# A change to a kernel

A Trainium2 kernel in raw Bass for eight cores. Each change is traced through the code before it is run; then its result is given, and at the end why.

## The inputs

From the reference program:

~~~python
kernel_name = 'mk_hybrid_d2_jaxref_r8_7bf472'
~~~

The reference program's inputs, by name, type and shape, before any split over the cores:

~~~text
L0_attn_a_hidden_states: float32 [4, 512, 256]
L0_attn_a_in_proj_w: float32 [512, 256]
L0_attn_a_gate_proj_w: float32 [512, 256]
L0_attn_a_out_proj_w: float32 [256, 512]
L0_attn_a_conv_weight: float32 [512, 4]
L0_attn_a_conv_bias: float32 [512]
L0_attn_a_dt_w: float32 [8, 64]
L0_attn_a_dt_b: float32 [8]
L0_attn_a_A_log: float32 [8, 64]
L0_attn_a_B: float32 [8, 64]
L0_attn_a_C: float32 [8, 64]
L0_attn_a_D: float32 [8, 64]
L0_attn_b_Wq: float32 [256, 256]
L0_attn_b_Wk: float32 [64, 256]
L0_attn_b_Wv: float32 [64, 256]
L0_attn_b_memory: float32 [64, 64]
L0_attn_b_memory_norm: float32 [64, 1]
L0_attn_b_memory_weight: float32 [1]
L0_ffn_SU_ug: float32 [256]
L0_ffn_SU_dp: float32 [1024]
L0_ffn_Wscale_ug: float32 [2048]
L0_ffn_Wscale_dp: float32 [256]
L0_ffn_W_up: float32 [1024, 256]
L0_ffn_W_gate: float32 [1024, 256]
L0_ffn_W_down: float32 [256, 1024]
L1_attn_a_W_c: float32 [256, 64]
L1_attn_a_b_c: float32 [64]
L1_attn_a_W_d: float32 [64, 768]
L1_attn_a_b_d: float32 [768]
L1_attn_a_W_o: float32 [256, 256]
L1_attn_a_b_o: float32 [256]
L1_attn_b_w_attn: float32 [256, 288]
L1_attn_b_w_out: float32 [256, 256]
L1_ffn_ln1_w: float32 [256]
L1_ffn_ln2_w: float32 [256]
L1_ffn_Wq: float32 [256, 256]
L1_ffn_Wk: float32 [256, 256]
L1_ffn_Wv: float32 [256, 256]
L1_ffn_Wo: float32 [256, 256]
L1_ffn_A: float32 [256, 16]
L1_ffn_B: float32 [16, 1024]
L1_ffn_W_in_base: float32 [1024, 256]
L1_ffn_W_up_base: float32 [1024, 256]
L1_ffn_W_down: float32 [256, 1024]
~~~

## The kernel

This version passes the check below. Parts that the changes do not touch are left out, as marked.

~~~python
from contextlib import ExitStack
import concourse.bass as bass
from concourse import mybir
P = 128
F32 = mybir.dt.float32
BF16 = mybir.dt.bfloat16
ALU = mybir.AluOpType
ACT = mybir.ActivationFunctionType
AX = mybir.AxisListType
CORES = 8
SEQS, T, D = 4, 512, 256
SHARERS = CORES // SEQS
TT = T // P
HALVES = 2
H = T // HALVES
HT = H // P
# ... lines 17 to 25 left out
HEADS = 16
QUADS = HEADS // 4
VW = 17
# ... lines 29 to 39 left out
LAST = len(MIXED) - 1
ATTENTION = ("local", "latent", "modulated", "shared")
ATTENDING = [l for l, kind in enumerate(MIXED) if kind in ATTENTION]
# ... lines 43 to 49 left out
    def at(self, key):
        return self.sem, self.values.get(key, 1)
# ... lines 52 to 56 left out
    def wait_free(self, pe):
        if self.last:
            pe.wait_ge((self.act if self.last == "act" else self.dve).sem, self.fills[self.last])
# ... lines 60 to 65 left out
def kind_of(l):
    return MIXED[l]
def hidden_stages(l, s):
    return [("hid", l, s, j) for j in range(FP)] + [("down", l, s), ("added", l, s)]
def front(l, s):
    kind = MIXED[l]
    parts = [(l, s, "k"), (l, s, "q")]
    stages = [("c", l, s)] if kind == "latent" else []
    if l == LAST:
        parts = [(l, s, "k")] + [(l, 0, "q")] * (s == HALVES - 1)
        stages = [("nT_own",)] * (s == HALVES - 1)
    for name in ("projection", "rest", "second", "parted"):
        stages += [(name, *p) for p in parts]
    stages.append(("values", l, s))
    return stages
def onward(l, s):
    kind = MIXED[l]
    stages = [("hT", l, s), ("out", l, s)] if kind in ("latent", "shared") else []
    if kind == "modulated":
        stages = [("hT", l, s), ("rank", l, s)] + hidden_stages(l, s)
    for l2 in range(l + 1, len(MIXED)):
        stages += [("stats", l2, s), ("norm", l2, s)]
        if MIXED[l2] == "modulated":
            stages.append(("rms", l2, s))
        stages.append(("nT", l2, s))
        if MIXED[l2] != "ffn":
# ... lines 92 to 97 stand in the diff
def weight(stage, weights):
    return weights.get(stage[0], 0.8)
def merged(first, second, lag, weights=DELAY, apart=False):
    out, a, b = [], 0.0, float(lag)
    first, second = list(first), list(second)
    while first or second:
        if first and (a <= b or not second):
            a, some = a + weight(first[0], weights), first
        else:
            b, some = b + weight(second[0], weights), second
        out.append(some.pop(0))
        if out[-1][0] == "down" and not apart:
            out.append(some.pop(0))
    return out
ORDER = [(l, s, g, i) for l in ATTENDING for s in range(1 if l == LAST else HALVES)
         for g in range(2 if MIXED[l] == "local" else 1) for i in range(4 * QUADS)]
FIRST = {(l, s, g): n for n, (l, s, g, i) in enumerate(ORDER) if i == 0}
QUAD_LIST = [(*o[:3], o[3] // 4) for o in ORDER if o[3] % 4 == 3]
GROUPS = [[(2, 0), (2, 1)], [(4, 0), (4, 1), (5, 0)], [(5, 1)], [(6, 0), (6, 1)], [(7, 0)]]
SPANS = []
for _g in GROUPS:
    _n = [n for n, o in enumerate(ORDER) if o[:2] in _g]
    SPANS.append((_n[0], _n[-1] + 1))
def span(n):
    return next((a, b) for a, b in SPANS if a <= n < b)
def in_span(n, m):
# ... lines 124 to 127 left out
def make_plan():
    plan = [(name, 0, s) for s in range(HALVES) for name in ("stats", "norm")]
    plan += [("nT", 0, s) for s in range(HALVES)] + [("ssm", 0)]
    plan += merged(onward(0, 0), onward(0, 1), 10, apart=True)
    later = {}
    gaps = {}
    def spread_out(stages, a, b, weights=WORK):
        total = sum(weight(x, weights) for x in stages)
        done = 0.0
        for x in stages:
            gaps.setdefault(a + min(int(done / total * (b - a)), b - a - 1), []).append(x)
            done += weight(x, weights)
    def cut(l, s, n):
        stages = onward(l, s)
        return stages[:n], stages[n:]
    for i in range(ELU_PARTS):
        gaps.setdefault(2 * (FIRST[2, 0, 0] + 2 + i), []).append(("elu", 2, 1, i))
    gaps.setdefault(2 * (FIRST[2, 0, 0] + 3 + ELU_PARTS), []).extend([("memory", 2, 1), ("remembered", 2, 1), ("fetch_small",)])
    for n in range(3 * DK):
        gaps.setdefault(2 * (FIRST[2, 0, 0] + 17 + 3 * n), []).append(("scale_mod", n))
    early, late2 = cut(2, 0, 3)
    spread_out(early, 2 * (FIRST[2, 1, 0] + 2), 2 * (FIRST[2, 1, 0] + 16))
    spread_out(onward(4, 0), 2 * (FIRST[4, 1, 0] + 2), 2 * (FIRST[5, 0, 0] - LEAD))
    early, late4 = cut(4, 1, 6)
    spread_out(early, 2 * (FIRST[5, 0, 0] + 2), 2 * (FIRST[5, 0, 0] + 14))
    between, late5 = cut(5, 0, 8)
    early, late5 = late5[:3], late5[3:]
    spread_out(early, 2 * (FIRST[5, 1, 0] + 2), 2 * (FIRST[5, 1, 0] + 14))
    early6, late6 = cut(6, 0, 6)
    spread_out(early6, 2 * (FIRST[6, 1, 0] + 2), 2 * (FIRST[6, 1, 0] + 14))
    after = {0: merged(late2, onward(2, 1), 7), 1: merged(late4, between, 0),
             2: merged(late5, onward(5, 1), 4),
             3: merged(late6, onward(6, 1), 4),
             4: [("hT", LAST, 0), ("rank", LAST, 0)] + hidden_stages(LAST, 0) + [("store",)]}
    for g, (a, b) in enumerate(SPANS):
        if g == 0:
            plan += [("elu", 2, 0, i) for i in range(ELU_PARTS)] + [("memory", 2, 0)]
        plan += [("early", n) for n in range(a, a + SPLIT) if split(n)]
        plan += [("ahead", n) for n in range(a, a + LEAD)] + [("remembered", 2, 0)] * (g == 0)
        for n in range(a, b):
# ... lines 168 to 174 stand in the diff
        return args[0]
    if name == "step" and in_span(args[0], args[0] + LEAD):
        return args[0] + LEAD
    return None
def peaks_at(stage):
    name, *args = stage
    if name not in ("ahead", "step_on"):
        return None
    m = args[0] + (LEAD if name == "step_on" else 0)
    a, b = span(args[0])
    if m % 4 == 0 and a < m <= b:
        return m // 4 - 1
    return None
def turned_at(stage):
    name, *args = stage
    if name == "last_quad":
        return args[0] // 4
    if name == "step_on":
        m = args[0] - 1
        if m > span(args[0])[0] and m % 4 == 0:
            return m // 4 - 1
    return None
def make_ring():
    ring, drained = {}, [-3, -2, -1]
    def take(key, at, until):
        i = drained.index(min(drained))
        assert drained[i] < at and key not in ring
        ring[key], drained[i] = i, until
    for n, stage in enumerate(PLAN):
        name, *args = stage
        m, at = rows_of(stage), 10 * n
        if m is not None:
            for t in range(HT):
                take(("rows", m, t), at + t, at + t)
        if name == "early":
            for t in range(HT):
                take(("early", *args, t), at + t, at + t)
        if name == "projection" and MIXED[args[0]] != "shared":
            take((name, *args), at + 2, 10 * PLAN.index(("rest", *args)))
        if name in ("nT", "hT", "c", "values", "out", "rank", "nT_own"):
# ... lines 215 to 220 stand in the diff
            take(("turned", turned_at(stage)), at + 4, at + 4)
    return ring
RING = make_ring()
HIDS = {stage[1:]: n for n, stage in enumerate([x for x in PLAN if x[0] == "hid"])}
def real(n):
    l, s, g, i = ORDER[n]
    return l != 5 or i % TT < HT * (s + 1)
def last_tile(l, s):
    return HT * (s + 1) - 1 if l == 5 else TT - 1
def first_query(l, s, kt):
    if l == 5:
        return max(0, kt - HT * s) * P
    return kt // 2 * P if l == LAST else 0
def last_key(l, s, t):
    if l == 5:
        return (HT * s + t + 1) * P
    return 2 * (t + 1) * P if l == LAST else T
def head_of_keys(kind, h):
    return {"local": h % 8, "shared": 0}.get(kind, h)
def build(nc, d, out, values):
    with ExitStack() as ctx:
        def sb(name, shape, dt=F32):
            return ctx.enter_context(nc.sbuf_tensor(name, shape, dt))
        def signal(name):
            return Signal(ctx.enter_context(nc.semaphore(name)), values.setdefault(name, {}))
        def bank(name, shape):
# ... lines 247 to 250 left out
            for k in shape[1:]:
                n *= k
            v = region[0:shape[0], at:at + n]
            if len(shape) == 3:
                v = v.rearrange("p (a b) -> p a b", a=shape[1])
            elif len(shape) == 4:
                v = v.rearrange("p (a b c) -> p a b c", a=shape[1], b=shape[2])
            return v, at + n
        ident = sb("ident", [P, P])
        ident_b = sb("ident_b", [P, P], BF16)
        causal = sb("causal", [P, 2, P], BF16)
        own_mask = sb("own_mask", [P, 2, 2, P], BF16)
        own_w = sb("own_w", [P, 2])
        conv_w = sb("conv_w", [P, CT, TAPS])
        ssm_vec = sb("ssm_vec", [P, 5, CT])
        decay = sb("decay", [P, CT])
        dt_w = sb("dt_w", [P, CT, SSM_HEADS])
        dt_b = sb("dt_b", [SSM_HEADS, 1])
        ff_sign = sb("ff_sign", [P, DK + FJ])
        mem_w = sb("mem_w", [P, 2])
        lat_c = sb("lat_c", [P, DK, P])
        lat_cb = sb("lat_cb", [P, 1])
        lat_rot = sb("lat_rot", [P, T])
        lat_d = sb("lat_d", [P, 3 * D])
        lat_db = sb("lat_db", [P, 2 * DK])
        lat_o = sb("lat_o", [P, DK, D])
        mod_a = sb("mod_a", [P, DK, RANK])
# ... lines 278 to 283 stand in the diff
            v, at = cut(wide[:, i, :], 0, [P, DK, FF])
            up_w.append(v)
            v, at = cut(wide[:, i, :], at, [P, DK, FF])
            gate_w.append(v)
            v, at = cut(wide[:, i, :], at, [P, FJ, D])
            down_w.append(v)
        small = sb("small", [P, 4490])
        ssm_in, at = cut(small, 0, [P, DK, INNER])
        ssm_gate, at = cut(small, at, [P, DK, INNER])
        ssm_out, at = cut(small, at, [P, CT, D])
        loc_q, at = cut(small, at, [P, DK, D])
        loc_kv, at = cut(small, at, [P, DK, 2, 64])
        loc_mem, at = cut(small, at, [P, DK, 4 * 65])
        mod_qkv, at = cut(small, 0, [P, DK, 3 * D])
        mod_b, at = cut(small, at, [RANK, FF])
        lat_vb, at = cut(small, at, [P, D])
        lat_ob, at = cut(small, at, [P, D])
        sh_q, at = cut(wide[:, 0, :], 0, [P, DK, 2, D])
        sh_o, at = cut(wide[:, 0, :], at, [P, DK, D])
        sh_k, at = cut(wide[:, 0, :], at, [P, DK, 2, P])
        sh_v, at = cut(wide[:, 0, :], at, [P, DK, 16])
        sh_rot, at = cut(wide[:, 0, :], at, [P, 2, T])
        x_own, at = cut(wide[:, 0, :], at, [P, HT, D])
        nrm_own, at = cut(wide[:, 0, :], at, [P, HT, D])
        nT_own, at = cut(wide[:, 0, :], at, [P, DK, H])
        modT, at = cut(wide[:, 0, :], at, [RANK, H])
        rankT, at = cut(wide[:, 0, :], at, [RANK, HALVES, H])
        x = sb("x", [P, TT, D])
        nrm = sb("nrm", [P, TT, D])
        nT = sb("nT", [P, DK, T])
# ... lines 314 to 320 left out
        values_ = [sb(f"values{i}", [P, TT, HEADS, VW]) for i in range(2)]
# ... lines 322 to 332 left out
        probs = sb("probs", [P, 2, 4, H])
# ... lines 334 to 337 left out
        oT = sb("oT", [P, 2, H])
# ... lines 339 to 348 left out
        sx, at = cut(q_all, 0, [P, CT, T])
        sg, at = cut(q_all, at, [P, CT, T])
        sa, at = cut(q_all, at, [P, 2, T])
        su, at = cut(q_all, at, [P, 2, T])
        comb, at = cut(q_all, at, [P, CT, T])
# ... lines 354 to 358 left out
        stage_ug, at = cut(k_all, 0, [P, 2, DK * FF])
        stage_ug = stage_ug.rearrange("p w (k f) -> p w k f", k=DK)
        stage_down, at = cut(k_all, at, [P, FJ, D])
        stage_wo, at = cut(k_all, at, [P, DK, D])
        had, at = cut(k_all, at, [P, P])
        ff_out, at = cut(k_all, at, [P, 1, D])
        ff_scale = probs[:, :, :, :].rearrange("p a b t -> p (a b t)").rearrange("p (w f) -> p w f", w=2)
        score = [bank(f"score{i}", [P, 2, T]) for i in range(2)]
        single = [bank(f"row{i}", [P, T]) for i in range(3)]
# ... lines 368 to 389 left out
        stacked = [{w: signal(f"stacked_{w}{s}") for w in "qk"} for s in range(HALVES)]
        pool_stacked = signal("pool_stacked")
        peak_in = [signal(f"peak_in{i}") for i in range(2)]
        ones_ready = signal("ones_ready")
        joined = signal("joined")
        peak_parts = signal("peak_parts")
        pv_done = signal("pv_done")
        sigma_in = signal("sigma_in")
        sigma_act = signal("sigma_act")
        sigma_ready = signal("sigma_ready")
        silu_done = signal("silu_done")
        mod_done = signal("mod_done")
        conv_tap = signal("conv_tap")
        skipped = signal("skipped")
        conv_out = signal("conv_out")
        ssm_x = signal("ssm_x")
        ssm_dve = signal("ssm_dve")
        ssm_act = signal("ssm_act")
        dt_ready = signal("dt_ready")
        decays = signal("decays")
        comb_ready = signal("comb_ready")
        dve_link = signal("dve_link")
        pool_link = signal("pool_link")
        butterfly = signal("butterfly")
        scaled = signal("scaled")
        folded = signal("folded")
        oa_ready = signal("oa_ready")
# ... lines 417 to 422 stand in the diff
            return slice(HT * s, HT * s + HT)
        def tokens(s):
            return slice(H * s, H * s + H)
        def by_half(b):
            return b.t[:, :].rearrange("p (c t) -> p c t", c=2)
        def keys_of(l):
            return k_stack[ATTENDING.index(l) % 2]
        def queries(l, s, g):
            return q_pairs[s][:, HEADS * g:HEADS * g + HEADS, :] if MIXED[l] == "local" else q_alone[s]
        def values_at(l):
            return values_[ATTENDING.index(l) % 2]
        def part_of(s, what):
            return 2 * s + (what == "k")
        def elu_input(l, what):
            return MIXED[l] == "local" and what == "q"
        def rest_at(l, s, what):
            if MIXED[l] == "shared" or elu_input(l, what):
                return rest_ready.at((l, s, what))
            return ring("projection", l, s, what).dve.at(("proj", l, s, what))
        def rows_in(l, what):
            return 64 if MIXED[l] == "local" and what == "k" else P
        def columns_in(l, what):
            return H if what == "k" and MIXED[l] in ("local", "shared") else 2 * H
        def stack(engine, l, s, what, level):
            kind, n = MIXED[l], part_of(s, what)
            if level:
                engine.wait_ge(*(second_part if level == 1 else part_ready).at((l, s, what)))
# ... lines 450 to 455 left out
            if kind == "local" and level == 0:
                engine.wait_ge(*ones_ready.at((l, s, "zeros" if what == "q" else "k")))
            for r, term in enumerate(TERMS8 if kind == "local" else TERMS16):
# ... lines 459 to 461 left out
                rows = slice(r * w, (r + 1) * w)
                src = part[0:rows_in(l, what), n, level, 0:columns_in(l, what)]
                if what == "k" and kind in ("local", "shared"):
                    dst = keys_of(l)[rows, 0:8, tokens(s)]
                elif what == "k":
                    dst = keys_of(l)[rows, :, tokens(s)]
                elif kind == "local":
                    dst = q_pairs[s][rows, :, :]
                else:
                    dst = q_alone[s][rows, :, :]
                sig = pool_stacked if on_pool(s, what, level) else stacked[s][what]
                engine.dma_start(dst, src).then_inc(*sig.next(l, 16))
# ... lines 474 to 480 left out
        with nc.Block() as block:
            @block.tensor
            def _(pe):
                def product(dst, pairs):
                    for i, (w, v) in enumerate(pairs):
                        last = nc.tensor.matmul(dst, w, v, start=i == 0, stop=i == len(pairs) - 1)
# ... lines 487 to 493 left out
                def nT_(l, s):
                    if l == 0 and s == 0:
                        pe.wait_ge(*ident_in.at("ident"))
                    b = ring("nT", l, s)
                    b.wait_free(pe)
                    pe.wait_ge(*nrm_ready.at((l, s)))
                    to_channels(b, nrm, HT * s).then_inc(*b.fill(("nT", l, s), "act"))
# ... lines 501 to 511 left out
                def latent_c(l, s):
                    b = ring("c", l, s)
                    pe.wait_ge(*resident.at("all"))
                    pe.wait_ge(*ring("nT", l, s).act.at(("nT", l, s)))
                    b.wait_free(pe)
                    product(b.t[:, 0:H], [(lat_c[:, k, :], nT[:, k, tokens(s)]) for k in range(DK)])\
                        .then_inc(*b.fill(("c", l, s), "dve"))
                def projection(l, s, what):
# ... lines 520 to 525 left out
                    src, cols = (nT_own, slice(0, H)) if own else (nT, tokens(s))
# ... lines 527 to 530 left out
                    else:
                        pe.wait_ge(*ring("nT", l, s).act.at(("nT", l, s)))
                    if kind == "shared":
                        b, w = score[1], sh_q if what == "q" else sh_k
                        b.wait_free(pe)
                        for r in range(2):
                            for c in range(DK if what == "q" else 1):
                                last = product(b.t[:, r, c * H:c * H + H],
# ... lines 539 to 543 left out
                    for c in range(DK):
                        o = (what == "k") * D + c * P
                        dst = by_half(b)[:, c, :]
# ... lines 547 to 550 left out
                        elif kind == "local":
                            last = product(dst, [(loc_q[:, k, c * P:c * P + P], src[:, k, cols]) for k in range(DK)])
                        elif kind == "latent":
                            last = product(dst, [(lat_d[:, o:o + P], rotated[:, cols])])
                        else:
                            last = product(dst, [(mod_qkv[:, k, o:o + P], src[:, k, cols]) for k in range(DK)])
                    last.then_inc(*b.fill(("proj", l, s, what), "act" if elu_input(l, what) else "dve"))
                def values_of(l, s):
# ... lines 559 to 561 left out
                    for t in range(HT):
                        ts = slice((HT * s + t) * P, (HT * s + t + 1) * P)
                        dst = by_half(b)[:, t, :]
                        if kind == "local":
                            last = product(dst[:, 0:64], [(nT[:, k, ts], loc_kv[:, k, 1, :]) for k in range(DK)])
                        elif kind == "latent":
                            last = product(dst, [(rotated[:, ts], lat_d[:, 2 * D:])])
                        elif kind == "shared":
                            last = product(dst[:, 0:16], [(nT[:, k, ts], sh_v[:, k, :]) for k in range(DK)])
                        else:
                            last = product(dst, [(nT[:, k, ts], mod_qkv[:, k, 2 * D:]) for k in range(DK)])
                    last.then_inc(*b.fill(("v", l, s), "dve" if kind == "latent" else "act"))
                def memory(l, s):
                    pe.wait_ge(*sigma_ready.at((l, s)))
                    b = score[1]
# ... lines 577 to 580 left out
                def row_scores(m, t):
# ... lines 582 to 587 left out
                    b = ring("rows", m, t)
                    k0, keys = H if split(m) else 0, last_key(l, s, t)
# ... lines 590 to 599 left out
                    last.then_inc(*b.fill(("rows", m, t), "dve"))
                def early_scores(m):
# ... lines 602 to 605 left out
                    for t in range(HT):
                        b = ring("early", m, t)
                        b.wait_free(pe)
                        nc.tensor.matmul(b.t[:, 0:H], queries(l, s, g)[0:STACK, h, t * P:t * P + P],
                                         keys_of(l)[0:STACK, head_of_keys(MIXED[l], h), 0:H], start=True, stop=True)\
                            .then_inc(*b.fill(("early", m, t), "dve"))
                def turn_peaks(q):
# ... lines 613 to 617 left out
                    for t in range(HT):
                        pe.wait_ge(*ring("rows", m, t).dve.at(("rows", m, t)))
                    nc.tensor.transpose(b.t[0:4 * HT, 0:P], peaks[:, q % 2, :, :].rearrange("p h t -> p (h t)"),
                                        ident[:, :]).then_inc(*b.fill(("peaks", q), "act"))
                def scores(n):
# ... lines 623 to 630 left out
                    b = score[n % 2]
# ... lines 632 to 643 left out
                def values_product(n):
# ... lines 645 to 655 left out
                    pe.wait_ge(*score[n % 2].act.at(("exp", n)))
                    for c in range(4):
                        hk = head_of_keys(kind, 4 * j + c)
                        last = nc.tensor.matmul(b.t[32 * c:32 * c + VW, q0:H], values_at(l)[:, kt, hk, :],
# ... lines 660 to 670 left out
                def out_product(l, s):
# ... lines 672 to 675 left out
                    for t in range(HT):
                        ts = slice((HT * s + t) * P, (HT * s + t + 1) * P)
                        last = product(by_half(b)[:, t, :], [(hT[:, k, ts], w[:, k, :]) for k in range(DK)])
                    last.then_inc(*b.fill(("out", l, s), "dve"))
                def mlp_input(l, s):
                    return (nT_own, slice(0, H)) if l == LAST else (nT, tokens(s))
                def rank(l, s):
# ... lines 683 to 686 left out
                    product(b.t[0:RANK, H:2 * H], [(mod_a[:, k, :], src[:, k, cols]) for k in range(DK)])
                    pe.wait_ge(*ring("hT", l, s).act.at(("hT", l, s)))
                    product(b.t[0:RANK, 0:H], [(mod_oa[:, k, :], hT[:, k, tokens(s)]) for k in range(DK)])\
                        .then_inc(*b.fill(("rank", l, s), "dve"))
                def hid(l, s, j):
# ... lines 692 to 694 left out
                    if j == 0:
# ... lines 696 to 698 left out
                        else:
                            pe.wait_ge(*folded.at("ug"))
                            pe.wait_ge(*ring("nT", l, s).act.at(("nT", l, s)))
                    b = score[HIDS[l, s, j] % 2]
                    b.wait_free(pe)
                    for c in range(2):
                        o = slice((2 * j + c) * P, (2 * j + c + 1) * P)
                        ts = slice(c * H, c * H + H)
                        terms = [(gate_w[i][:, k, o], src[:, k, cols]) for k in range(DK)]
                        if kind == "modulated":
                            terms.append((mod_b[:, o], rankT[:, s, :]))
# ... lines 710 to 712 left out
                def down(l, s):
# ... lines 714 to 718 left out
                    for t in range(HT):
                        for j in range(FJ):
                            if t == 0 and j % 2 == 0:
                                pe.wait_ge(*score[HIDS[l, s, j // 2] % 2].dve.at(("hid", l, s, j // 2)))
# ... lines 723 to 725 left out
                def fold_wide(w, k):
                    b, src = score[1], (up_w, gate_w)[w][0]
# ... lines 728 to 732 left out
                def fold_down(i):
                    b = score[1]
# ... lines 735 to 741 left out
                def wo_a():
                    b = single[2]
# ... lines 744 to 749 left out
                def ssm(l):
                    pe.wait_ge(*ssm_w_in.at("all"))
                    for s in range(HALVES):
                        pe.wait_ge(*ring("nT", l, s).act.at(("nT", l, s)))
                    for c in range(CT):
                        b = single[(c + 2) % 3]
                        b.wait_free(pe)
                        product(b.t[:, :], [(ssm_in[:, k, c * P:c * P + P], nT[:, k, :]) for k in range(DK)])\
                            .then_inc(*b.fill(("ssm_x", c), "act"))
                    for c in range(CT):
                        b = score[c // 2]
                        if c % 2 == 0:
                            b.wait_free(pe)
                        last = product(b.t[:, c % 2, :], [(ssm_gate[:, k, c * P:c * P + P], nT[:, k, :]) for k in range(DK)])
# ... lines 764 to 766 left out
                    b = single[2]
# ... lines 768 to 775 left out
                    pe.wait_ge(*dt_ready.at(l))
                    out_bank = score[0]
                    def to_heads(c):
                        b = single[c % 2]
                        b.wait_free(pe)
                        nc.tensor.matmul(b.t[:, :], spread[:, c, :], dt8, start=True, stop=True)\
                            .then_inc(*b.fill(("dtc", c), "dve"))
                    def to_out(c):
                        if c == 0:
                            out_bank.wait_free(pe)
                        pe.wait_ge(*comb_ready.at(c))
                        for t in range(TT):
                            last = nc.tensor.matmul(out_bank.t[:, t // 2, t % 2 * D:t % 2 * D + D], comb[:, c, t * P:t * P + P],
                                                    ssm_out[:, c, :], start=c == 0 and t % 2 == 0, stop=c == CT - 1 and t % 2 == 1)
                        if c == CT - 1:
                            last.then_inc(*out_bank.fill(("out", l), "dve"))
                    for c in range(CT):
                        to_heads(c)
                        if c == 2:
                            wo_a()
                        if c >= 2:
                            to_out(c - 2)
                        if c in (1, 2):
                            fold_wide(*folds[c])
                    to_out(CT - 2)
                    fold_wide(*folds[CT - 1])
# ... lines 802 to 809 stand in the diff
                            scores(args[0])
                        if m is not None:
                            row_scores(m, 0)
                            row_scores(m, 1)
                    if name in ("step_on", "last_quad"):
                        n = args[0] - (name == "step_on")
                        if (name == "last_quad" or in_span(args[0], n)) and real(n):
                            values_product(n)
                    if peaks_at(stage) is not None:
                        turn_peaks(peaks_at(stage))
                    if turned_at(stage) is not None:
                        turn_out(turned_at(stage))
                    stages = {"ssm": ssm, "nT": nT_, "nT_own": nT_own_, "c": latent_c, "projection": projection,
                              "values": values_of, "memory": memory, "hT": hT_, "out": out_product, "rank": rank,
                              "hid": hid, "down": down, "early": early_scores}
                    if name in stages:
                        stages[name](*args)
            @block.vector
            def _(dve):
                def link(ins):
                    ins.then_inc(*dve_link.next("link"))
                    dve.wait_ge(dve_link.sem, dve_link.count)
                def drain(b, ins, key="d"):
                    ins.then_inc(*b.dve.next(key))
                    dve.wait_ge(b.dve.sem, b.dve.count)
                def var(l, s):
# ... lines 836 to 845 left out
                def own_half(dst, s, src):
                    link(nc.vector.tensor_scalar(dst[:, s, :], src[:, HT * s, :], own_w[:, 0:1], None, op0=ALU.mult))
                    return nc.vector.scalar_tensor_tensor(dst[:, s, :], src[:, HT * s + 1, :], own_w[:, 1:2], dst[:, s, :],
                                                          ALU.mult, ALU.add)
                def norm(l, s):
                    dve.wait_ge(*rstd_ready.at((l, s)))
                    if l:
                        dve.wait_ge(*ring("nT", l - 1, s).filled.at(("nT", l - 1, s)))
# ... lines 854 to 872 left out
                def rotate_shared(l, s, what):
# ... lines 874 to 876 left out
                    heads = c // H
                    b, e, r = score[1], exact[:, i, 0:c], rest[:, i, 0:c]
                    e3, r3 = (v.rearrange("p (c t) -> p c t", c=heads) for v in (e, r))
                    rot = [sh_rot[:, k, tokens(s)].unsqueeze(1).broadcast_to([P, heads, H]) for k in range(2)]
# ... lines 881 to 891 left out
                def left_over(l, s, what):
# ... lines 893 to 908 left out
                    if MIXED[l] == "latent":
                        for k in range(DK):
                            cols = slice(k * H, k * H + H)
# ... lines 912 to 921 left out
                def elu(l, s, i):
                    e, r = exact[:, s, :], heads_out[:, tiles(s), :].rearrange("p t d -> p (t d)")
                    y = sigma[:, :, :].rearrange("p c t -> p (c t)")
                    if i == 0:
                        if s:
                            dve.wait_ge(*score[1].filled.at(("mem", l, s - 1)))
# ... lines 928 to 931 left out
                    elif i < ELU_PARTS - 1:
                        n = T // (ELU_PARTS - 3)
                        cols = slice((i - 2) * n, (i - 1) * n)
# ... lines 935 to 940 left out
                def memory_add(l, s):
                    b = score[1]
                    dve.wait_ge(*b.filled.at(("mem", l, s)))
                    dve.wait_ge(*prep_act.at("memory"))
# ... lines 945 to 951 left out
                def rotate(l, s):
# ... lines 953 to 955 left out
                    nc.vector.scalar_tensor_tensor(rotated[:, tokens(s)], b.t[:, 0:H], lat_cb[:, :], lat_rot[:, tokens(s)],
# ... lines 957 to 968 left out
                def row_peaks(m, t):
                    l, s, g, h = ORDER[m]
                    b = ring("rows", m, t)
                    dve.wait_ge(*b.filled.at(("rows", m, t)))
                    keys = last_key(l, s, t) - (H if split(m) else 0)
                    ins = nc.vector.tensor_reduce(peaks[:, m // 4 % 2, h % 4, t:t + 1], b.t[:, 0:keys], AX.X, ALU.max, negate=True)
                    if not (split(m) and h % 4 == 3 and t == HT - 1):
                        ins.then_inc(*b.dve.next(("rows", m, t)))
                        return
                    drain(b, ins, ("rows", m, t))
                    v, n = peaks[:, m // 4 % 2, :, :], m - 3 - span(m)[0]
                    nc.vector.tensor_tensor(v, v, early_peaks[:, n:n + 4, :], ALU.min).then_inc(*joined.next(m // 4))
                def early_peaks_of(m):
                    for t in range(HT):
                        b = ring("early", m, t)
                        dve.wait_ge(*b.filled.at(("early", m, t)))
                        nc.vector.tensor_reduce(early_peaks[:, m - span(m)[0], t:t + 1], b.t[:, 0:H], AX.X, ALU.max, negate=True)\
                            .then_inc(*b.dve.next(("early", m, t)))
                def finish_quad(q):
# ... lines 988 to 999 left out
                    if kind == "local" and j == QUADS - 1:
                        cols = slice(g * P, g * P + P)
# ... lines 1002 to 1011 left out
                def rank(l, s):
                    b = ring("rank", l, s)
                    dve.wait_ge(*mod_done.at((l, s)))
                    nc.vector.scalar_tensor_tensor(rankT[:, s, :], b.t[0:RANK, H:2 * H], 0.1, modT[:, :],
                                                   ALU.mult, ALU.mult).then_inc(*b.dve.next(("rank", l, s)))
                def hid(l, s, j):
                    n = HIDS[l, s, j]
                    b = score[n % 2]
# ... lines 1020 to 1025 left out
                def added(l, s):
                    b = ring("down", l, s)
                    dve.wait_ge(*b.filled.at(("down", l, s)))
                    dst = x_own[:, :, :] if l == LAST else x[:, tiles(s), :]
                    drain(b, nc.vector.tensor_tensor(dst, dst, by_half(b), ALU.add), ("down", l, s))
                def wo_a():
                    dve.wait_ge(*single[2].filled.at("oa"))
                    nc.vector.tensor_copy(mod_oa[:, :, :], single[2].t[:, 0:DK * RANK].rearrange("p (k r) -> p k r", k=DK))\
                        .then_inc(*single[2].dve.next("oa"))
                    dve.wait_ge(*single[2].dve.at("oa"))
# ... lines 1036 to 1039 left out
                def ssm(l):
# ... lines 1041 to 1046 left out
                    for c in range(CT):
                        dve.wait_ge(*conv_tap.at(c))
                        dve.wait_ge(*single[(c + 2) % 3].act.at(("ssm_x", c)))
# ... lines 1050 to 1059 left out
                    b = single[2]
# ... lines 1061 to 1073 left out
                    for c in range(CT):
                        b = single[c % 2]
# ... lines 1076 to 1087 left out
                    b = score[0]
# ... lines 1089 to 1095 left out
                stages = {"stats": var, "norm": norm, "rms": rms_norm, "ssm": ssm, "c": rotate, "projection": rotate_shared,
                          "rest": left_over, "parted": third, "values": latent_values, "remembered": memory_add,
                          "out": add_out, "rank": rank, "hid": hid, "added": added, "elu": elu,
                          "early": early_peaks_of}
                for stage in PLAN:
                    name, *args = stage
                    m = rows_of(stage)
# ... lines 1103 to 1105 left out
                    if turned_at(stage) is not None:
                        finish_quad(turned_at(stage))
# ... lines 1108 to 1110 left out
            def _(act):
                def evacuate(b, key, dst):
                    act.wait_ge(*b.filled.at(key))
                    nc.scalar.activation(dst, by_half(b), ACT.Copy).then_inc(*b.act.next(key))
                def first(l, s, what):
# ... lines 1116 to 1127 left out
                    elif kind == "latent":
                        for k in range(DK):
                            cols = slice(k * H, k * H + H)
# ... lines 1131 to 1146 left out
                def values_of(l, s):
# ... lines 1148 to 1154 left out
                    if kind == "local":
                        dst, src = vs[:, :, 0:8, 0:8], vt[:, :, 0:64].rearrange("p t (h d) -> p t h d", h=8)
                    elif kind == "shared":
                        dst, src = vs[:, :, 0, 0:16], vt[:, :, 0:16]
                    else:
                        dst, src = vs[:, :, :, 0:16], vt.rearrange("p t (h d) -> p t h d", h=HEADS)
                    nc.scalar.activation(dst, src, ACT.Copy).then_inc(*b.act.next(("v", l, s)))
                def step(n):
                    l, s, g, i = ORDER[n]
                    q0 = first_query(l, s, i % TT)
                    b = score[n % 2]
# ... lines 1166 to 1181 left out
                def out_quad(q):
# ... lines 1183 to 1186 left out
                    nc.scalar.activation(oT[:, q % 2, :], pv.t[:, 0:H], ACT.Copy).then_inc(*pv.act.next(q))
                def hid(l, s, j):
                    n = HIDS[l, s, j]
                    b = score[n % 2]
# ... lines 1191 to 1195 left out
                def rank(l, s):
                    b = ring("rank", l, s)
                    act.wait_ge(*b.filled.at(("rank", l, s)))
                    nc.scalar.activation(modT[:, :], b.t[0:RANK, 0:H], ACT.Tanh).then_inc(*mod_done.next((l, s)))
                def fold_wide(w, k):
                    b = score[1]
# ... lines 1202 to 1204 left out
                def fold_down(i):
                    b = score[1]
# ... lines 1207 to 1211 left out
                def ssm(l):
# ... lines 1213 to 1217 left out
                    for c in range(CT):
                        if c >= 2:
                            to_x(c - 2)
                        b = single[(c + 2) % 3]
# ... lines 1222 to 1230 left out
                    for i in range(2):
                        b = score[i]
# ... lines 1233 to 1235 left out
                    nc.scalar.activation(mem_w[:, 0:1], mem_w[:, 0:1], ACT.Sigmoid).then_inc(*prep_act.next("memory"))
# ... lines 1237 to 1248 left out
                    for c in range(CT):
                        b = single[c % 2]
# ... lines 1251 to 1260 left out
                stages = {"nT": lambda l, s: evacuate(ring("nT", l, s), ("nT", l, s), nT[:, :, tokens(s)]),
# ... lines 1262 to 1265 left out
                for stage in PLAN:
                    name, *args = stage
                    if name == "step" and real(args[0]):
                        step(args[0])
# ... lines 1270 to 1273 left out
                    if peaks_at(stage) is not None:
                        peaks_out(peaks_at(stage))
# ... lines 1276 to 1278 left out
            def _(pool):
                before = []
                def alone(sig, key, op, *args, **more):
                    if before:
                        pool.wait_ge(*before[-1])
                    op(*args, **more).then_inc(*sig.next(key))
                    before.append((sig.sem, sig.count))
                def rsqrt(dst, src, key, s):
                    pool.wait_ge(*var_ready.at(key))
                    alone(rstd_ready, key, nc.gpsimd.tensor_tensor, dst[:, tiles(s)], src[:, tiles(s)],
                          minus_half[:, tiles(s)], ALU.pow)
                def rms_of(l, s):
                    ts, key = tiles(s), (l, s, "rms")
                    alone(pool_link, key, nc.gpsimd.tensor_tensor, rms_in[:, ts], mv[:, ts, 1], rstd[:, ts], ALU.mult)
                    alone(pool_link, key, nc.gpsimd.tensor_tensor, rms_in[:, ts], rms_in[:, ts], rstd[:, ts], ALU.mult)
                    alone(pool_link, key, nc.gpsimd.tensor_scalar, rms_in[:, ts], rms_in[:, ts], 1e-6, None, op0=ALU.add)
                    alone(rstd_ready, key, nc.gpsimd.tensor_tensor, rms[:, ts], rms_in[:, ts], minus_half[:, ts], ALU.pow)
                def combine(src, dst, key):
                    alone(pool_link, key, nc.gpsimd.tensor_tensor, dst[0], src[0], src[1], ALU.add)
                    alone(butterfly, key, nc.gpsimd.tensor_tensor, dst[1], src[0], src[1], ALU.subtract)
                def clear(l, s):
                    kind = MIXED[l]
                    pool.wait_ge(*nrm_ready.at((l, s)))
                    if kind == "local":
                        alone(ones_ready, (l, s, "zeros"), nc.gpsimd.memset, q_flat[s][64:STACK, 2048:], 0.0)
                        return
                    n = 1 if kind == "shared" else HEADS
                    alone(ones_ready, (l, s), nc.gpsimd.memset, key_words(l, s)[:, 0:n][STACK:STACK + 3], TWO_ONES)
                def key_words(l, s):
                    return k_flat[ATTENDING.index(l) % 2].rearrange("p (h t) -> p h t", h=HEADS)[:, :, P * s:P * s + P]
                def clear_first(l, s):
                    words = key_words(l, s)[:, 0:8]
                    alone(ones_ready, (l, s, "k"), nc.gpsimd.memset, words[64:STACK], 0.0)
                    alone(ones_ready, (l, s), nc.gpsimd.memset, words[STACK:STACK + 3], TWO_ONES)
                    alone(ones_ready, (l, s, "first zeros"), nc.gpsimd.memset, q_flat[s][64:STACK, 0:2048], 0.0)
                def prepare():
                    for v in values_:
                        alone(ones_set, "ones", nc.gpsimd.memset, v[:, :, :, :], 1.0)
                    pool.wait_ge(*fold_in.at("all"))
                    for w in range(2):
                        src, dst = stage_ug[:, w], (up_w, gate_w)[w][0]
                        combine([src[:, k, :] for k in range(DK)], [dst[:, k, :] for k in range(DK)], ("ug", w))
                    pool.wait_ge(*down_in.at("all"))
                    src, dst = stage_down, down_w[0]
                    for bit in (1, 2, 4):
                        a, b = (v.rearrange("p (a two b) d -> p two a (b d)", two=2, b=bit) for v in (src, dst))
                        combine([a[:, 0], a[:, 1]], [b[:, 0], b[:, 1]], "down")
                        src, dst = dst, src
                    for w, k in folds:
                        pool.wait_ge(*score[1].act.at(("fold", w, k)))
                        v = (up_w, gate_w)[w][0][:, k, :]
                        alone(folded, "ug", nc.gpsimd.tensor_tensor, v, v, ff_scale[:, w, :], ALU.mult)
                def scale_down():
                    for i in range(2):
                        pool.wait_ge(*score[1].act.at(("fold_down", i)))
                        v = down_w[0][:, 4 * i:4 * i + 4, :]
                        alone(folded, "down", nc.gpsimd.tensor_tensor, v, v, ff_out[:, :, :].broadcast_to([P, 4, D]), ALU.mult)
                def scale_mod(n):
                    wt, i = ((gate_w[1], 1), (up_w[1], 1), (mod_qkv, 0))[n // DK]
                    k = n % DK
                    pool.wait_ge(*(mod_in if i else small_in).at("all"))
                    alone(scaled, "all", nc.gpsimd.tensor_scalar, wt[:, k, :], wt[:, k, :], mod_ln[:, i, k:k + 1], None,
                          op0=ALU.mult)
                def peaks_split(q):
                    pool.wait_ge(*ring("peaks", q).act.at(("peaks", q)))
                    m, p = peak_rest[:, q % 2, :], peak_part[:, q % 2, :, :]
                    alone(pool_link, q, nc.gpsimd.tensor_tensor, m, m, p[:, 0, :], ALU.subtract)
# ... lines 1346 to 1351 stand in the diff
                        rsqrt(rstd, veps, tuple(args), args[1])
                        if MIXED[args[0]] == "modulated":
                            rms_of(*args)
                    if name == "nT" and args == [1, 0]:
                        scale_down()
                        for s in range(HALVES):
                            clear_first(2, s)
                    if name == "nT" and MIXED[args[0]] in ATTENTION:
                        clear(*args)
                    if name == "ssm":
                        prepare()
                    if name == "scale_mod":
                        scale_mod(*args)
                    if name in LEVELS and on_pool(*args[1:], LEVELS.index(name)):
                        stack(pool, *args, LEVELS.index(name))
                    if peaks_at(stage) is not None:
                        peaks_split(peaks_at(stage))
            @block.sync
            def _(sp):
                def fetch(sig, key, pairs):
                    for dst, src in pairs:
                        sp.dma_start(dst, src).then_inc(*sig.next(key, 16))
                def peak_rows(q):
                    l, s, g, j = QUAD_LIST[q]
                    sp.wait_ge(*peak_parts.at(q))
                    for r in range(3):
                        sp.dma_start(queries(l, s, g)[STACK + r:STACK + r + 1, 4 * j:4 * j + 4, :], peak_part[:, q % 2, r, :])\
                            .then_inc(*peak_in[q % 2].next(q, 16))
                def whole(pairs):
                    return [(dst[tuple(slice(None) for _ in dst.shape)], d[name]) for dst, name in pairs]
# ... lines 1382 to 1396 left out
                for stage in PLAN:
                    name, *args = stage
                    if name in LEVELS and not on_pool(*args[1:], LEVELS.index(name)):
                        stack(sp, *args, LEVELS.index(name))
                    if peaks_at(stage) is not None:
                        peak_rows(peaks_at(stage))
                    if name == "fetch_small":
                        for s in range(HALVES):
                            sp.wait_ge(*score[1].filled.at(("mem", 2, s)))
# ... lines 1406 to 1421 left out
def kernel(**inputs):
# ... lines 1423 to 1429 left out
    def rows(a):
# ... lines 1431 to 1444 left out
    dt_w = np.zeros((P, CT, SSM_HEADS), f32)
    spread = np.zeros((SSM_HEADS, CT, P), f32)
# ... lines 1447 to 1450 left out
    loc_mem = np.zeros((8, 4, 4, 2, 4, 65), f32)
    for q in range(4):
        loc_mem[:, q, :, :, q, 0:64] = get(b, "memory").reshape(4, 2, 8, 64).transpose(2, 0, 1, 3)
# ... lines 1454 to 1463 left out
    arrays = {
# ... lines 1465 to 1474 left out
        "ff_scale": rows(get(f, "Wscale_ug")).reshape(P, 2, FF),
        "ff_sign": np.concatenate([get(f, "SU_ug").reshape(DK, P), get(f, "SU_dp").reshape(FJ, P)]).T,
        "ff_out": rows(get(f, "Wscale_dp")).reshape(P, 1, D),
        "loc_q": tiles(two_tiles(get(b, "Wq").T, 8)),
        "loc_kv": np.stack([tiles(dims_first(get(b, "Wk").T, 1, 8, 8)), tiles(get(b, "Wv").T)], 2),
        "loc_mem": loc_mem.reshape(P, 2, 4 * 65), "mem_w": rows(np.repeat(get(b, "memory_weight"), 2)),
# ... lines 1481 to 1486 left out
        "lat_vb": rows(get(a, "b_d")[2 * D:]), "lat_o": tiles(get(a, "W_o")), "lat_ob": rows(get(a, "b_o")),
# ... lines 1488 to 1502 left out
    for core in range(CORES):
        seq, mine = divmod(core, SHARERS)
        mask = np.zeros((P, 2, 2, P), f32)
        mask[:, :, mine, :] = masks
        mask[:, :, mine + 1:, :] = -1e38
        own = np.zeros((P, 2), f32)
        own[:, mine] = 1
        maps.append({**arrays, "in_x": np.ascontiguousarray(x[seq]), "in_own_mask": mask.astype(bf16), "in_own_w": own})
# ... lines 1511 to 1522 left out
~~~

## The check

Each version is built for the chip and then run in the instruction-level simulator with its race detector on. The run must end, and the outputs must be finite and agree with the reference within bounds. A version can fail by a data race, a semaphore race, a deadlock, NaN or inf, wrong values, a read of memory that it has not written, or a refusal by the build. The simulator fills memory that was never written with NaN and refuses most reads of bytes that still belong to an earlier tile.

## Change 1, to the kernel above

~~~diff
--- before.py
+++ after.py
@@ -92,6 +92,8 @@
             return stages + front(l2, s)
         stages += hidden_stages(l2, s)
     return stages
+WARM = {("memory", 2, 0): 3, ("ahead", 0): 10, ("early", 64): 2, ("ahead", 64): 2, ("nT", 5, 0): 3, ("step", 85): 4,
+        ("nT", 6, 1): 2, ("ahead", 128): 3, ("nT", 7, 1): 3, ("ahead", 160): 6}
 WORK = {"hid": 3.4, "down": 3.4, "projection": 1.7, "values": 1.7, "out": 1.7, "memory": 3}
 DELAY = {"hid": 3.4, "down": 3.4, "projection": 2, "values": 1.7, "out": 3, "memory": 3, "stats": 3, "norm": 3, "rms": 2, "nT": 2.5,
          "hT": 2.5, "rest": 1.5, "second": 1, "parted": 1.5, "rank": 3, "c": 2, "added": 1}
@@ -168,7 +170,13 @@
             plan += [("step", n), *gaps.get(2 * n, []), ("step_on", n), *gaps.get(2 * n + 1, [])]
         plan += [("last_quad", b - 1)] + after[g]
     return plan
-PLAN = make_plan()
+def kept_warm(plan):
+    out = []
+    for stage in plan:
+        out += [("warm", *stage)] * (stage in WARM) + [stage]
+    assert len(out) == len(plan) + len(WARM)
+    return out
+PLAN = kept_warm(make_plan())
 def rows_of(stage):
     name, *args = stage
     if name == "ahead":
@@ -215,6 +223,9 @@
             take((name, *args), at + 2, at + 2)
         if name == "down":
             take((name, *args), at + 2, 10 * PLAN.index(("added", *args)))
+        if name == "warm":
+            for i in range(2):
+                take((name, *args, i), at + i, at + i)
         if peaks_at(stage) is not None:
             take(("peaks", peaks_at(stage)), at + 3, at + 3)
         if turned_at(stage) is not None:
@@ -278,6 +289,7 @@
         mod_oa = sb("mod_oa", [P, DK, RANK])
         mod_ln = sb("mod_ln", [P, 2, DK])
         minus_half = sb("minus_half", [P, TT])
+        warm_in = sb("warm_in", [P, H])
         wide = sb("wide", [P, 2, 6144])
         up_w, gate_w, down_w = [], [], []
         for i in range(2):
@@ -417,6 +429,7 @@
         ones_set = signal("ones_set")
         prep_act = signal("prep_act")
         result_out = signal("result_out")
+        warm_set = signal("warm_set")
         def ring(*key):
             return single[RING[key]]
         def tiles(s):
@@ -802,8 +815,22 @@
                     to_out(CT - 1)
                     for i in range(2):
                         fold_down(i)
+                def warm(*place):
+                    pe.wait_ge(*warm_set.at("zeros"))
+                    score[0].wait_free(pe)
+                    banks = [score[0].t[:, 0, :], score[0].t[:, 1, :]]
+                    for i in range(2):
+                        b = ring("warm", *place, i)
+                        b.wait_free(pe)
+                        banks.append(b.t[:, :])
+                    for n in range(WARM[place]):
+                        for r, dst in enumerate(banks):
+                            rows = slice(32 * r, 32 * r + VW)
+                            nc.tensor.matmul(dst[:, 0:H], warm_in[rows, 0:P], warm_in[rows, :], start=True, stop=True)
                 for stage in PLAN:
                     name, *args = stage
+                    if name == "warm":
+                        warm(*args)
                     if name in ("ahead", "step"):
                         m = rows_of(stage)
                         if name == "step" and real(args[0]):
@@ -1346,6 +1373,7 @@
                     alone(pool_link, q, nc.gpsimd.tensor_copy, p[:, 1, :], m)
                     alone(peak_parts, q, nc.gpsimd.tensor_tensor, p[:, 2, :], m, p[:, 1, :], ALU.subtract)
                 alone(pool_link, "half", nc.gpsimd.memset, minus_half[:, :], -0.5)
+                alone(warm_set, "zeros", nc.gpsimd.memset, warm_in[:, :], 0.0)
                 for stage in PLAN:
                     name, *args = stage
                     if name == "stats":
~~~

### Trace

**1. The diff, hunk by hunk.**
- `WARM`: ten plan stages mapped to repeat counts from 2 to 10.
- `kept_warm`: inserts `("warm", *stage)` before each of them and asserts the count; `PLAN` is built from it.
- `make_ring`: two `single` banks per warm stage, taken at `at` and `at + 1`.
- `warm_in`: SBUF [128, 256] fp32, 1 KiB per partition.
- `warm_set`: one new semaphore.
- PE `warm`: waits, then four matmuls per trip, on row slices at partitions 0, 32, 64 and 96, into the two banks of `score[0]` and two ring banks.
- Pool: one memset of `warm_in`.

**2. Do all ten keys occur exactly once in the plan?** `ORDER` gives layer 2 two halves, two groups and 16 entries: 0..63. Layers 4, 5 and 6 give 32 each (64..95, 96..127, 128..159) and layer 7 gives 16 (160..175). The spans start at 0, 64, 112, 128 and 160. `("ahead", n) for n in range(a, a + LEAD)` yields 0, 64, 128 and 160 once each. `("memory", 2, 0)` comes once, from the `g == 0` line. `("step", 85)` lies in span 64..112. `("nT", 5, 0)`, `("nT", 6, 1)` and `("nT", 7, 1)` come from `onward(4, 0)`, `onward(5, 1)` and `onward(6, 1)`, each used once. `("early", 64)` needs `split(64)`, whose body is left out, so that term of the assert is open.

**3. Do the names agree?** For `("warm", "memory", 2, 0)`, `name` is "warm" and `args` is `["memory", 2, 0]`. `take((name, *args, i), ...)` stores `("warm", "memory", 2, 0, 0)` and `(..., 1)`. `ring("warm", *place, i)` looks up the same keys, and `WARM[place]` sees the tuple `("memory", 2, 0)`. `peaks_at` and `turned_at` test `name`, which is "warm", and return None. `rows_of` also tests names. `HIDS` counts only "hid" stages and `PLAN.index` runs on the new plan. The names agree.

**4. Who writes `warm_in` before PE reads it?** `alone(warm_set, "zeros", nc.gpsimd.memset, warm_in[:, :], 0.0)` writes every partition and all 256 columns, before the pool's plan loop. Its only predecessor in `before` there is the `minus_half` memset, which needs nothing from PE. The semaphore goes to 1, the value that `warm_set.at("zeros")` names. It has one increment and one key, so no other increment can meet the wait. The reads `warm_in[rows, 0:P]` and `warm_in[rows, :]` touch partitions 0..16, 32..48, 64..80 and 96..112, all written. This closes.

**5. Are the operands legal?** Stationary is [17, 128], moving [17, 256], output [128, 256] fp32: 1 KiB of a 2 KiB bank, with N = 256 within 512. Row starts are 0, 32, 64 and 96, and each 17-row slice fits its 32-row tile. The Trainium skill's TensorE page allows tile positions at 0/32/64/96 matching the operand start. No explicit tile position is passed; whether the builder derives one for 96 is not shown. Memset on the Pool goes to SBUF, not PSUM.

**6. Can two row tiles meet in one bank?** The Trainium skill's PSUM page says that two TensorE writes from different row tiles into one bank collide. Tiles 0 and 1 write the two 2 KiB halves of `score[0]`. Tiles 2 and 3 write ring banks, so the question is whether both `take` calls can return the same one.
- The first take sets `drained[i]` to 10n. The second picks the minimum. It repeats bank i only if both other entries are above 10n, which needs two open holds.
- Long holds are a non-shared "projection" until "rest" and a "down" until "added".
- `front` places projection k, projection q, rest k, rest q, so a warm stage between these would be exposed.

**7. Warm places against open holds.**
- ("ahead", 0), ("early", 64) and the ("ahead", 64/128/160) stages open a span. The preceding `after[g]` has run its fronts out, and `front` ends with "parted" and "values", after "rest". ("memory", 2, 0) stands likewise after the fronts of layer 2.
- ("nT", 5, 0): the fronts of layer 4 ended in `after[0]`; the only front in these gaps is that of (5, 0), which follows this stage.
- ("nT", 7, 1): the other half contributes at most projection k of layer 7, since `parts = [(l, s, "k")]` at s = 0. One hold leaves two banks.
- ("nT", 6, 1): if layer 5 gives hT, out, stats, norm, nT, c and two projections as its first eight, `late5[:3]` contains both rests, placed in gaps of span 2 before `after[2]`. Without "c" the rests come earlier.

**8. ("step", 85), the closest case.** `spread_out(onward(4, 0), 2 * (80 + 2), 2 * (96 - LEAD))` starts at gap 164. The warm stage follows gap 169. With hT 0.8, out 1.7, stats, norm and nT 0.8 each, the first projection begins at 4.9 of about 14.8 work units if layer 5 has no "c" and no "rms". With `LEAD` 2 the width is 24: 4.9/14.8·24 = 7.9, gap 171. With `LEAD` 4 the width is 20: 6.6, gap 170. Both come after the warm stage. If layer 5 is "shared", its projections use `score[1]` and hold no ring bank. A much larger `LEAD` with a latent layer 5 could overlap. `LEAD` and `MIXED` are left out, so a small doubt stays.

**9. Are the old contents of the banks free?** `score[0].wait_free(pe)` and `b.wait_free(pe)` wait for the last fill's reader. At ("step", 85) the last fill of `score[0]` is `scores(84)`, read by ScalarE in step 84. That reader needs no later PE instruction. The ring assert `drained[i] < at` places each drain in an earlier stage, or in the warm stage itself. No wait cycle appears.

**10. Warm calls no `fill` and signals nothing. Does a reader then race?** The next non-PE access to such a bank follows a later PE fill with its own increment. The TensorE page states that matmuls complete in program order, so that increment covers the warm write. The next `wait_free` waits on the same old reader, already past. Readers of older fills have finished by step 9. The accumulating `pv` bank is not named, and ring and score groups close inside one stage, so `start=True` clearing a bank's bits destroys no open sum.

**11. Row tiles against the neighbouring real matmuls.** Inside `warm`, trip n + 1 uses the same tile per bank as trip n. After it come transposes, `row_scores`, `early_scores` or `scores`. The early product uses `[0:STACK, ...]`, with STACK above 64 (`q_flat[s][64:STACK, ...]`), and transposes use all 128 rows. `memory` goes to `score[1]`. None is a small row tile following into a warmed bank.

**12. Ring shifts and space.** Extra takes move later bank choices, but `take` still picks the minimum, and the future holds are unchanged. Fixed uses such as `single[2]` in `ssm` come before the first warm stage. SBUF grows by 1 KiB per partition; the total cannot be formed. One semaphore is added.

**13. Weighing.** The riskiest new access is the pair of ring writes from row tiles 2 and 3; the `min(drained)` choice separates them at the places examined. The unsignalled writes are closed by `wait_free` and in-order matmul completion. What remains open is the left-out constants and the builder's treatment of row start 96. The forecast is a pass.

Verdict before the run: it passes the check (chance of passing: 80 in 100).

### Result

The version failed with a data race.

~~~text
PsumBankConflict: PSUM bank conflict (core 0): PE WRITE(row1) and the earlier PE WRITE(row1) both use PSUM bank 5, partitions 0-31, and nothing orders them: the earlier instruction is PE instruction #207 and engine PE is only synchronized with PE instructions through #196. PSUM collision: two Tensor Engine matmuls from different row tiles (stationary operands at SBUF partitions 64 and 96, tiling mode 32x128) write the same PSUM bank quadrant (partitions 0-127 and 0-127) without ordering. The PE array runs different row tiles of one tiling mode concurrently; on trn2 this is NRT error 1004 (PSUM_COLLISION) at 4 or more fp32 columns per matmul and silently wrong sums at 1-2 columns.
Prior Instruction I-344 :  PE Matmult out=[dt.float32@row1_set:[[512, 128], [1, 256]]] in=[dt.float32@warm_in_set+16384:[[256, 17], [1, 256]], dt.float32@warm_in_set+16384:[[256, 17], [1, 128]]] start_tensor_calc=True stop_tensor_calc=True tile_size=(32, 128) tile_position=(64, 0) 
Current Instruction I-359 :  PE Matmult out=[dt.float32@row1_set:[[512, 128], [1, 256]]] in=[dt.float32@warm_in_set+24576:[[256, 17], [1, 256]], dt.float32@warm_in_set+24576:[[256, 17], [1, 128]]] start_tensor_calc=True stop_tensor_calc=True tile_size=(32, 128) tile_position=(96, 0) 
~~~

## Trying a fix

The later write, I-359, reads `warm_in` from partition 96 (r = 3); the earlier, I-344, PE instruction #207, read it from 64 (r = 2). Both fill `row1`. With PE synchronized through #196, #207 is the eleventh of the twelve matmuls of ("memory", 2, 0). Its takes leave `row1` at 10n and another bank at 10n + 1. "memory" takes none, so the next warm, likely ("ahead", 0), takes the third bank, then `row1`. Step 6 compared only the two takes of one stage. `wait_free` sees only old readers, since warm calls no `fill`; that missing completion set the fault off. A repair must order warm writes before later PE writes. Waiting at the end of `warm` also covers `score[0]`.

~~~diff
--- before.py
+++ after.py
@@ -431,4 +431,5 @@
         result_out = signal("result_out")
         warm_set = signal("warm_set")
+        warm_done = signal("warm_done")
         def ring(*key):
             return single[RING[key]]
@@ -827,5 +828,7 @@
                         for r, dst in enumerate(banks):
                             rows = slice(32 * r, 32 * r + VW)
-                            nc.tensor.matmul(dst[:, 0:H], warm_in[rows, 0:P], warm_in[rows, :], start=True, stop=True)
+                            last = nc.tensor.matmul(dst[:, 0:H], warm_in[rows, 0:P], warm_in[rows, :], start=True, stop=True)
+                    last.then_inc(*warm_done.next("warm"))
+                    pe.wait_ge(warm_done.sem, warm_done.count)
                 for stage in PLAN:
                     name, *args = stage
~~~

Matmuls complete in program order, so the count on the last one covers all the matmuls of a warm stage, and PE issues nothing further until it arrives. Every later row tile then meets finished writes. The wait depends only on matmuls already issued, so it adds no cycle. The pattern is that of `link` on the vector engine. One semaphore is added. A different fault hidden behind the first, such as one in a left-out part, remains possible but looks unlikely. Chance of passing: 88 in 100.

The patched version passed the check.

The run confirms that waiting for each warm stage's last matmul removes the reported race; the patched version was not run on a chip. It adds more order than needed: PE also stops before real matmuls that are not small row tiles. A wait at the head of the next `warm` would close the reported pair, so "A repair must order warm writes before later PE writes" is too wide.

## Why change 1 failed

The Trainium skill's PSUM page decides: TensorE writes from different row tiles may not meet in one bank, and software must keep them apart. Before the change the ring banks' printed writers recorded a `fill`, so the next `wait_free` waited for a reader that itself followed the write. On a chip the page gives error 1004 at 256 columns when such writes meet; whether this pair overlaps in time was not run.

The trace in hindsight. Step 11 went wrong. It says "Inside `warm`, trip n + 1 uses the same tile per bank as trip n" and then checks only transposes, row, early and score products, and `memory`. It never set one warm beside the next.

Step 6 had the collision rule in hand but asked only whether the two takes of a single warm coincide. Running `take` for two successive warms would have shown a bank passing from `r` = 2 to `r` = 3.

Step 10 holds for readers on other engines, but it did not ask about a later warm's write. Step 9's reading of `wait_free` holds for earlier readers, not for warm writes.

Step 5's open point on row 96 is settled by the message: `tile_position=(96, 0)`. Step 13's closing by the bank choice fails with step 11, and its sentence that the unsignalled writes are closed by `wait_free` and in-order completion is false for one warm after another.

To carry over. When a change adds row-tiled matmuls into rotated PSUM banks without a recorded fill, run the rotation across successive calls and check that no bank passes from one row tile to another of the same tiling mode without a wait or an explicit drain for the earlier write to complete.
